# A change to a kernel

A Trainium2 kernel in raw Bass. Each change is traced through the code before it is run; then its result is given, and at the end why.

## The inputs

From the reference program:

~~~python
kernel_name = 'mk_gps_d1_gnn_r8_51a154'
~~~

The reference program's inputs, by name, type and shape:

~~~text
x: float32 [1250, 512]
src: int32 [20000]
dst: int32 [20000]
edge_weight: float32 [20000]
L0_gnn_U: float32 [512, 64]
L0_gnn_s: float32 [64]
L0_gnn_Vt: float32 [64, 512]
L0_gnn_bias: float32 [512]
L0_mix_Wqkv: float32 [1536, 512]
L0_mix_Wout: float32 [512, 512]
L0_mix_bout: float32 [512]
L0_ffn_ln1_g: float32 [512]
L0_ffn_ln1_b: float32 [512]
L0_ffn_Wr: float32 [512, 64]
L0_ffn_codebook: float32 [64, 64]
L0_ffn_W1: float32 [64, 512, 256]
L0_ffn_b1: float32 [64, 256]
L0_ffn_W2: float32 [64, 256, 512]
L0_ffn_b2: float32 [64, 512]
L0_ffn_Ws1: float32 [512, 1024]
L0_ffn_bs1: float32 [1024]
L0_ffn_Ws2: float32 [1024, 512]
L0_ffn_bs2: float32 [512]
L0_ffn_ffln_g: float32 [512]
L0_ffn_ffln_b: float32 [512]
L0_ffn_Wf1: float32 [512, 256]
L0_ffn_bf1: float32 [256]
L0_ffn_Wf2: float32 [256, 512]
L0_ffn_bf2: float32 [512]
~~~

## The kernel

This version passes the check below. Parts that the changes do not touch are left out, as marked.

~~~python
from contextlib import contextmanager
import concourse.bass as bass
from concourse import mybir
F32 = mybir.dt.float32
F16 = mybir.dt.float16
BF16 = mybir.dt.bfloat16
F32R = mybir.dt.float32r
I32 = mybir.dt.int32
U32 = mybir.dt.uint32
ALU = mybir.AluOpType
ACT = mybir.ActivationFunctionType
AX = mybir.AxisListType
N = 1250
D = 512
E_EDGES = 20000
P = 125
NT = N // P
PW = P + 1
KD = D // 128
RANK = 64
HEADS = 8
PAIRS = HEADS // 2
EC = E_EDGES // P
BC = 8
OH_RING = 4
BANK = 512
EPS = 1e-5
NE = 64
DR = 64
DFF = 256
DSH = 1024
SB = DSH // 128
TEMP = 0.7
SHARED_SCALE = 0.25
SLOTS = 64
TILES = (2 * N + (SLOTS - 1) * NE) // SLOTS
GROUPS = [(0, 4), (4, 7), (7, 10)]
PAIR_TILES = TILES // 2
BODY = 6
STEPS = TILES // BODY
UNSURE = -(-(TILES * SLOTS - 2 * N // SLOTS * SLOTS) // N)
STEPS_MIN = 2 * N // (SLOTS * BODY)
W_RING = 8
W_AHEAD = 2
STORE_LAG = 4
EARLY_LOADS = W_RING // 2
RELAY_LAG = 2
W1_COLS = KD * DFF
B1_AT = W1_COLS + 2 * D
W_COLS = B1_AT + 2
SPLIT = {"u": 1, "wqkv": 1 + KD, "wout": 2 + KD, "vt": 3 + KD, "wr": 4 + KD, "ws1": 5 + KD, "ws2": 6 + KD, "wf1": 7 + KD,
         "wf2": 8 + KD}
MADE_NODES, MADE_FILLS, MADE_IDENT, MADE_BEFORE, MADE_IDS, MADE_ZEROS = 1, 6, 7, 8, 12, 13
MADE_NODE_COLS, MADE_EXPERT_IDS, MADE_EDGES = 1, 3, 6
ZEROED_HT, ZEROED_CTX, ZEROED_FFT = 2, 3, 5
TABLE_ENDS, TABLE_BODIES, TABLE_TILES, TABLE_SLOTS = 1, 2, 3, 4
AHEAD = 2
CHUNK_AHEAD = 32
def done(n):
    return n + 1 + AHEAD
def freed(n, ring=2):
    return n + 1 + AHEAD - ring
def tile_done(j):
    return j + 1 + BODY
def tile_freed(j, ring):
    return j + 1 + BODY - ring
def copied(j):
    return j + 2
def slot_of(expert):
    return (expert + EARLY_LOADS) & (W_RING - 1)
class Steps:
    def __init__(self):
        self.n, self.turns = 0, 0
    def one(self):
        self.n += 1
        return 1
    def now(self):
        return self.n + self.turns
    @contextmanager
    def loop(self, it, count, each):
        start, self.turns = self.n, it * each
        yield
        assert self.n == start + each, self.n - start
        self.n, self.turns = start + each * count, 0
class Region:
    def __init__(self, nc, start, end):
        self.nc, self.at, self.end = nc, start, end
    def place(self, name, shape, dtype=F32):
        size = mybir.dt.size(dtype)
        for n in shape[1:]:
            size *= n
        tensor = self.nc.alloc_sbuf_tensor_at(name, shape, dtype, offset=self.at)
        self.at += (size + 31) // 32 * 32
        assert self.at <= self.end, (name, self.at, self.end)
        return tensor
def gps_layer(nc, x, src, dst, edge_weight, u, s, vt, gnn_bias, wqkv_t, wout_t, bout, ln1_g, ln1_b, wr, codebook_t,
# ... lines 97 to 102 left out
    before = keep.place("before", [P, P], BF16)
# ... lines 104 to 141 left out
    q_sb = mid.place("q_sb", [P, NT, D])
    agg_sb = mid.place("agg_sb", [128, NT, PW])
    kv = Region(nc, mid.at, top)
    k_sb = kv.place("k_sb", [P, NT, D])
# ... lines 146 to 149 left out
    wqkv_hi = pe_.place("wqkv_hi", [128, KD, 3 * D], F32R)
    wqkv_lo = pe_.place("wqkv_lo", [128, KD, 3 * D], F32R)
# ... lines 152 to 156 left out
    xnt_hi = [pe_.place(f"xnt_hi{i}", [128, KD, PW], F32R) for i in range(2)]
    xnt_lo = [pe_.place(f"xnt_lo{i}", [128, KD, PW], F32R) for i in range(2)]
# ... lines 159 to 163 left out
    q_exp = [pe_.place(f"q_exp{i}", [P, D]) for i in range(2)]
    q_top = pe_.place("q_top", [P, HEADS])
    q_sum = pe_.place("q_sum", [P, HEADS])
    q_inv = pe_.place("q_inv", [P, HEADS])
    k_top = pe_.place("k_top", [P, D])
# ... lines 169 to 236 left out
    earlier = zone2.place("earlier", [P, NT + 1, NE], BF16)
# ... lines 238 to 280 left out
    bank = [nc.alloc_psum_tensor(f"bank{i}", [128, BANK], F32) for i in range(8)]
    t_rows = nc.dram_tensor("t_rows", (N, RANK), F32, kind="Internal").ap()
    h_rows = nc.dram_tensor("h_rows", (N, D), F32, kind="Internal").ap()
    slot_table = nc.dram_tensor("slot_table", (128 * PAIR_TILES, 1), I32, kind="Internal").ap()
    tile_expert_d = nc.dram_tensor("tile_expert_d", (P, 1), I32, kind="Internal").ap()
    expert_rows = nc.dram_tensor("expert_rows", (TILES * SLOTS, D), F32, kind="Internal").ap()
    def sem(name):
        return nc.alloc_semaphore(name)
    def sems(names):
        return [sem(n) for n in names.split()]
# ... lines 291 to 295 left out
    xn_done, xn_turned, xnt_hi_done, xnt_lo_done, t_mm, t_done = sems(
        "xn_done xn_turned xnt_hi_done xnt_lo_done t_mm t_done")
# ... lines 298 to 301 left out
    q_mm, k_mm, v_mm, q_sub_done, q_exp_done = sems(
        "q_mm k_mm v_mm q_sub_done q_exp_done")
    k_top_done, k_copied, v_copied, agg_closed, agg_copied = sems("k_top_done k_copied v_copied agg_closed agg_copied")
# ... lines 305 to 322 left out
    made, made_dve, dve_step, halves_hi, halves_lo = sems("made made_dve dve_step halves_hi halves_lo")
# ... lines 324 to 351 left out
    WIDE = 112
    def load_tokens(eng, to, of, signal):
        eng.dma_start(to[0:WIDE], of[0:WIDE]).then_inc(signal, 16)
        eng.dma_start(to[WIDE:P], of[WIDE:P]).then_inc(signal, 16)
    def turned(b):
        return bank[b][:, 0:KD * PW].rearrange("p (k c) -> p k c", k=KD)
# ... lines 358 to 391 left out
        for par in range(2):
# ... lines 393 to 416 left out
        def relay(e, turn):
            sp.wait_ge(w_loaded[e], 16 * turn)
            sp.sem_inc(experts_here, 1)
# ... lines 420 to 438 left out
        for par in range(2):
# ... lines 440 to 444 left out
        def keep_hm(t):
            pool.wait_ge(hm_done, t + 1)
            pool.wait_ge(bf2_added, t + 1)
            pool.tensor_tensor(x_sb[:, t, :], x_sb[:, t, :], hmoe[t % 2][:], ALU.add).then_inc(hm_kept, 1)
# ... lines 449 to 500 left out
        def fetch_pair(q, v):
            pool.wait_ge(pair_turned, tile_freed(q, 3))
            pool.tensor_copy(pair_idx[v][:], slot_token[:, bass.ds(q, 1)]).then_inc(pair_index_done, 1)
            pool.wait_ge(table_moved, 16 * (2 + UNSURE))
            pool.wait_ge(pair_index_done, q + 4)
            pool.indirect_dma_start(pair_rows[v][:], None, h_rows,
                                    bass.IndirectOffsetOnAxis(ap=pair_idx[v][:], axis=0)).then_inc(pair_fetched[v], 16)
        def store_pair(q, v):
            for par in range(2):
                j = 2 * q + par
                pool.wait_ge(down_copied, j + 1)
                pool.dma_start(expert_rows[bass.ds(j * SLOTS, SLOTS), :].rearrange("s (h c) -> h s c", h=2),
                               down[v][:, par, :]).then_inc(down_stored[v], 16)
# ... lines 514 to 552 left out
    def _(act):
        for signal in (xnt_hi_done, rows_scaled, rows_hi_done, q_exp_done, k_copied, v_copied,
                       q_tile_done, qT_hi_done, agg_hi_done, hT_hi_done, rT_done, x1_std_done, z_std_done):
            act.sem_inc(signal, AHEAD)
        for signal in (up_act, pairT_done):
            act.sem_inc(signal, BODY)
        act.wait_ge(gnn_loaded, 32)
        act.activation(u_hl[:, :, 0:RANK], u_raw[:], ACT.Copy).then_inc(halves_hi, 1)
        act.wait_ge(moments_done, NT)
        act.wait_ge(made, MADE_FILLS)
        act.activation(std[:], moments[:, :, 1], ACT.Sqrt, bias=eps_col[:]).then_inc(std_done, 1)
        with act.Fori(0, NT // 2) as it:
            for par in range(2):
                t = 2 * it + par
                act.wait_ge(xn_turned, done(t))
                act.wait_ge(t_mm, freed(t))
                act.activation(xnt_hi[par][:, :, 0:P], turned(6 + par)[:, :, 0:P], ACT.Copy).then_inc(xnt_hi_done, 1)
        act.wait_ge(wqkv_loaded, 16)
        for k in range(KD):
            act.activation(wqkv_hi[:, k, :], wqkv_raw[:, k, :], ACT.Copy).then_inc(halves_hi, 1)
        act.wait_ge(halves_lo, SPLIT["wqkv"])
        def scale_rows(batch, half, turn):
            act.wait_ge(gathered[half], 16 * BC * (turn + 1))
            for c in range(BC):
                last = act.activation(rows[half][:, c, :], rows[half][:, c, :], ACT.Copy,
                                      scale=weight_sb[:, bass.ds(batch * BC + c, 1)])
            last.then_inc(rows_scaled, 1)
            act.wait_ge(rows_scaled, done(batch))
            act.wait_ge(chunk_mm, BC * (batch - 1) + CHUNK_AHEAD)
            act.activation(rows_hl[half][:, :, 0:RANK], rows[half][:], ACT.Copy).then_inc(rows_hi_done, 1)
        act.wait_ge(t_mm, done(NT - 1))
        act.wait_ge(edges_loaded, 48)
        act.wait_ge(made_dve, MADE_EDGES)
        with act.Fori(0, NT // 2) as it:
            for par in range(2):
                t = 2 * it + par
                act.wait_ge(xn_turned, done(NT + t))
                act.wait_ge(v_mm, freed(t))
                act.activation(xnt_hi[par][:, :, 0:P], turned(6 + par)[:, :, 0:P], ACT.Copy).then_inc(xnt_hi_done, 1)
                scale_rows(2 * t, 0, t)
                act.wait_ge(q_sub_done, done(t))
                act.activation(q_exp[par][:], q_exp[par][:], ACT.Exp).then_inc(q_exp_done, 1)
                act.wait_ge(k_mm, done(t))
                act.activation(k_sb[:, t, :], bank[4][0:P, :], ACT.Copy).then_inc(k_copied, 1)
                act.wait_ge(v_mm, done(t))
                act.activation(v_sb[:, t, :, 0:128], bank[5][0:P, :].rearrange("p (a c) -> p a c", a=PAIRS),
                               ACT.Copy).then_inc(v_copied, 1)
                scale_rows(2 * t + 1, 1, t)
        act.wait_ge(agg_closed, 1)
        for b, (lo, hi) in enumerate(GROUPS):
            act.activation(agg_sb[:, lo:hi, :], bank[b][:, 0:(hi - lo) * PW].rearrange("p (t c) -> p t c", c=PW),
                           ACT.Copy).then_inc(agg_copied, 1)
        act.wait_ge(wout_loaded, 16)
        act.activation(wout_hi[:], wout_raw[:], ACT.Copy).then_inc(halves_hi, 1)
        act.wait_ge(update_loaded, 144)
        act.activation(vt2_hi[:], vt2_raw[:], ACT.Copy).then_inc(halves_hi, 1)
        act.wait_ge(update_loaded, 144)
        act.activation(wr_hl[:, :, 0:DR], wr_raw[:], ACT.Copy).then_inc(halves_hi, 1)
        with act.Fori(0, NT) as t:
            act.wait_ge(k_sub_done, t + 1)
            act.activation(k_sb[:, t, :], k_sb[:, t, :], ACT.Exp).then_inc(k_exp_done, 1)
        act.wait_ge(ctx_turned, 1)
        act.activation(ctxT_hi[:], bank[5][:, :].rearrange("p (a c) -> p a c", a=PAIRS), ACT.Copy).then_inc(ctxT_hi_done, 1)
        for pair in range(PAIRS):
            act.wait_ge(m_mm, pair + 1)
            act.activation(m_hi[:, pair, :], bank[(3, 4, 6, 7)[pair]][:, :], ACT.Copy).then_inc(m_hi_done, 1)
        with act.Fori(0, NT // 2) as it:
            for par in range(2):
                t = 2 * it + par
                act.wait_ge(q_turned, freed(t))
                act.activation(q_tile[par][:], q_sb[:, t, :], ACT.Copy).then_inc(q_tile_done, 1)
                act.wait_ge(g_mm, freed(t))
                act.activation(agg_hi[par][:], agg_sb[:, t, :], ACT.Copy).then_inc(agg_hi_done, 1)
            for par in range(2):
                t = 2 * it + par
                act.wait_ge(q_turned, done(t))
                act.wait_ge(y_mm, freed(t))
                act.activation(qT_hi[par][:, :, 0:P], turned(7 * par)[:, :, 0:P], ACT.Copy).then_inc(qT_hi_done, 1)
            for par in range(2):
                t = 2 * it + par
                act.wait_ge(x1_moments_done, done(t))
                act.wait_ge(x1_rstd_done, freed(t))
                act.activation(x1_std[par][:], x1_moments[par][:, 1:2], ACT.Sqrt, bias=eps_col[:]).then_inc(x1_std_done, 1)
            for par in range(2):
                t = 2 * it + par
                act.wait_ge(z_var_done, done(t))
                act.wait_ge(z_rstd_done, freed(t))
                act.activation(z_std[par][:], z_var[par][:], ACT.Sqrt, bias=eps_col[:]).then_inc(z_std_done, 1)
            for par in range(2):
                t = 2 * it + par
                act.wait_ge(h_turned, done(t))
                act.activation(hT_hi[:, :, t, 0:P], turned(7 * par)[:, :, 0:P], ACT.Copy).then_inc(hT_hi_done, 1)
            for par in range(2):
                t = 2 * it + par
                act.wait_ge(r_mm, done(t))
                act.wait_ge(l_mm, freed(t))
                act.activation(rT[par][:], bank[3 + par][:, 0:PW], ACT.Copy).then_inc(rT_done, 1)
        act.wait_ge(ws1_loaded, 16)
        act.activation(ws1_hi[:], ws1_raw[:], ACT.Copy).then_inc(halves_hi, 1)
        act.wait_ge(ws2_loaded, 64)
        act.activation(ws2_hi[:], ws2_raw[:], ACT.Copy).then_inc(halves_hi, 1)
        act.wait_ge(gap_done, 1)
        act.activation(gap[:], gap[:], ACT.Exp).then_inc(gap_exp, 1)
        act.wait_ge(ws2_loaded, 64)
        for g, (lo, hi) in enumerate(GROUPS):
# ... lines 658 to 664 left out
            if g == 0:
                act.wait_ge(combine_turned, NT)
                for n, (first, end) in enumerate(GROUPS):
                    act.activation(combineT[:, first:end, :], bank[n][0:NE, 0:128 * (end - first)].rearrange("p (t c) -> p t c", c=128)[:, :, 0:P],
                                   ACT.Copy).then_inc(combineT_done, 1)
        act.wait_ge(wf1_g_done, KD)
        act.activation(wf1_hi[:], wf1_g[:], ACT.Copy).then_inc(halves_hi, 1)
        act.activation(wf2_hi[:], wf2_raw[:], ACT.Copy).then_inc(halves_hi, 1)
        def take_down(j, n, turn):
            v, par = n // 2, n % 2
            act.wait_ge(down_mm, tile_done(j))
            if par == 0:
                act.wait_ge(down_stored[v], 32 * turn)
            act.activation(down[v][:, par, :], bank[6 + par][:, 0:D // 2], ACT.Copy).then_inc(down_copied, 1)
        def turn_pair(q, v):
            act.wait_ge(pair_turned, tile_done(q))
            act.wait_ge(up_mm, tile_freed(2 * q, BODY))
            act.activation(pair_rowsT[v][:], bank[v % 2][:, :].rearrange("p (k c) -> p k c", k=KD), ACT.Copy).then_inc(pairT_done, 1)
        def act_step(it, first=False, final=False):
# ... lines 684 to 698 left out
        def act_skip(it, final=False):
            act.wait_ge(pairT_done, tile_done(BODY // 2 * it))
            act.sem_inc(pairT_done, BODY // 2 - final)
            act.wait_ge(up_act, tile_done(BODY * it - 1))
            act.sem_inc(up_act, BODY)
            act.wait_ge(down_copied, BODY * it - 1)
            act.sem_inc(down_copied, BODY + final)
# ... lines 706 to 708 left out
        act_step(0, first=True)
# ... lines 710 to 719 left out
        for g, (lo, hi) in enumerate(GROUPS):
# ... lines 721 to 736 left out
    def _(dve):
        for signal in (xn_done, xnt_lo_done, t_done, rows_lo_done, q_sub_done, k_top_done, qT_lo_done,
                       agg_lo_done, g_sum_done, y_sum_done, x1_done, x1_parts_done, x1_moments_done, z_var_done, x1_rstd_done, z_done, z_rstd_done,
                       h_done, hT_lo_done, logits_done):
# ... lines 741 to 743 left out
        own = Steps()
# ... lines 745 to 756 left out
        dve.wait_ge(std_done, 1)
        dve.reciprocal(rstd[:], std[:]).then_inc(dve_step, own.one())
        dve.wait_ge(halves_hi, SPLIT["u"])
        dve.tensor_tensor(u_hl[:, :, RANK:2 * RANK], u_raw[:], u_hl[:, :, 0:RANK].bitcast(F32),
                          ALU.subtract).then_inc(halves_lo, 1)
        dve.wait_ge(dve_step, own.now())
        dve.wait_ge(gnn_loaded, 32)
        def normed(t, par, item):
            dve.wait_ge(xn_turned, freed(item))
            dve.tensor_scalar(xn[par][:], x_sb[:, t, :], moments[:, t, 0:1], rstd[:, bass.ds(t, 1)],
                              ALU.subtract, ALU.mult).then_inc(xn_done, 1)
        def xnt_low(par, item):
            dve.wait_ge(xnt_hi_done, done(item))
            dve.tensor_tensor(xnt_lo[par][:, :, 0:P], turned(6 + par)[:, :, 0:P],
                              xnt_hi[par][:, :, 0:P].bitcast(F32), ALU.subtract).then_inc(xnt_lo_done, 1)
        with dve.Fori(0, NT // 2) as it, own.loop(it, NT // 2, 4):
            for par in range(2):
# ... lines 774 to 776 left out
            for par in range(2):
                t = 2 * it + par
                dve.wait_ge(t_mm, done(t))
                dve.tensor_copy(t_sb[:, t, :], bank[4 + par][0:P, 0:RANK]).then_inc(dve_step, own.one())
                dve.wait_ge(dve_step, own.now())
                dve.tensor_tensor(t_sb[:, t, :], t_sb[:, t, :], bank[4 + par][0:P, RANK:2 * RANK], ALU.add).then_inc(dve_step, own.one())
                dve.wait_ge(dve_step, own.now())
                dve.tensor_tensor(t_sb[:, t, :], t_sb[:, t, :], s_row[:], ALU.mult).then_inc(t_done, 1)
        for k in range(KD):
            dve.wait_ge(halves_hi, SPLIT["wqkv"] - KD + k + 1)
            dve.tensor_tensor(wqkv_lo[:, k, :], wqkv_raw[:, k, :], wqkv_hi[:, k, :].bitcast(F32),
                              ALU.subtract).then_inc(halves_lo, 1)
        dve.wait_ge(edges_loaded, 48)
        dve.tensor_copy(src_f[:], src_sb[:]).then_inc(made_dve, 1)
        dve.wait_ge(halves_lo, SPLIT["wqkv"])
        dve.memset(v_sb[:, :, :, 128:130], 1.0).then_inc(made_dve, 1)
        dve.memset(k_top[:], -3.0e38).then_inc(made_dve, 1)
        dve.wait_ge(made_dve, MADE_EDGES)
        dve.wait_ge(agg_opened, 1)
        def onehots(batch, half, first, last):
            for c in range(first, last):
                chunk = batch * BC + c
                dve.wait_ge(chunk_mm, chunk + 1 - OH_RING + CHUNK_AHEAD)
                dve.tensor_scalar(onehot[(half * BC + c) % OH_RING][:], node_of_col[:].rearrange("p t c -> p (t c)"),
                                  src_f[:, bass.ds(chunk, 1)], None, ALU.is_equal).then_inc(onehot_done, 1)
        def rows_low(batch, half):
            dve.wait_ge(rows_hi_done, done(batch))
            dve.tensor_tensor(rows_hl[half][:, :, RANK:2 * RANK], rows[half][:],
                              rows_hl[half][:, :, 0:RANK].bitcast(F32), ALU.subtract).then_inc(rows_lo_done, 1)
        with dve.Fori(0, NT // 2) as it, own.loop(it, NT // 2, 8):
            for par in range(2):
                t = 2 * it + par
                normed(t, par, NT + t)
                rows_low(2 * t, 0)
                onehots(2 * t, 0, 0, 4)
                xnt_low(par, NT + t)
                onehots(2 * t, 0, 4, BC)
                psq = bank[3][0:P, :].rearrange("p (h c) -> p h c", h=HEADS)
                qe = q_exp[par][:].rearrange("p (h c) -> p h c", h=HEADS)
                dve.wait_ge(q_mm, done(t))
                dve.reduce_max(q_top[:], psq, AX.X).then_inc(dve_step, own.one())
                dve.wait_ge(dve_step, own.now())
                dve.tensor_tensor(qe, psq, q_top[:].unsqueeze(2).broadcast_to([P, HEADS, RANK]),
                                  ALU.subtract).then_inc(q_sub_done, 1)
                rows_low(2 * t + 1, 1)
                onehots(2 * t + 1, 1, 0, 3)
                dve.wait_ge(k_mm, done(t))
                dve.wait_ge(k_top_done, freed(t, 1))
                dve.tensor_tensor(k_top[:], k_top[:], bank[4][0:P, :], ALU.max).then_inc(k_top_done, 1)
                dve.wait_ge(q_exp_done, done(t))
                dve.reduce_sum(q_sum[:], qe, AX.X).then_inc(dve_step, own.one())
                dve.wait_ge(dve_step, own.now())
                dve.reciprocal(q_inv[:], q_sum[:]).then_inc(dve_step, own.one())
                dve.wait_ge(dve_step, own.now())
                dve.tensor_tensor(q_sb[:, t, :].rearrange("p (h c) -> p h c", h=HEADS), qe,
                                  q_inv[:].unsqueeze(2).broadcast_to([P, HEADS, RANK]), ALU.mult).then_inc(dve_step, own.one())
                onehots(2 * t + 1, 1, 3, BC)
        dve.wait_ge(agg_closed, 1)
        dve.wait_ge(k_top_turned, 1)
        dve.reduce_max(k_top_col[:], turned(6)[:, :, 0:P], AX.X).then_inc(dve_step, own.one())
        dve.wait_ge(dve_step, own.now())
        dve.tensor_copy(k_top_wide[:], k_top_col[:].unsqueeze(2).broadcast_to([128, PAIRS, P])).then_inc(k_top_wide_done, 1)
        dve.wait_ge(k_copied, done(NT - 1))
        dve.wait_ge(k_top_back, 1)
        with dve.Fori(0, NT) as t:
            dve.tensor_tensor(k_sb[:, t, :], k_sb[:, t, :], bank[7][0:P, :], ALU.subtract).then_inc(k_sub_done, 1)
        dve.wait_ge(halves_hi, SPLIT["wout"])
        dve.tensor_tensor(wout_lo[:], wout_raw[:], wout_hi[:].bitcast(F32), ALU.subtract).then_inc(halves_lo, 1)
        dve.wait_ge(halves_hi, SPLIT["vt"])
        dve.tensor_tensor(vt2_lo[:], vt2_raw[:], vt2_hi[:].bitcast(F32), ALU.subtract).then_inc(halves_lo, 1)
        dve.wait_ge(halves_hi, SPLIT["wr"])
        dve.tensor_tensor(wr_hl[:, :, DR:2 * DR], wr_raw[:], wr_hl[:, :, 0:DR].bitcast(F32),
                          ALU.subtract).then_inc(halves_lo, 1)
        dve.wait_ge(ctx_mm, PAIRS)
        dve.wait_ge(zeroed, ZEROED_CTX)
        for pair in range(PAIRS):
            at = 132 * (pair % 2)
            dve.reciprocal(k_inv[:, pair:pair + 1], bank[3 + pair // 2][:, at + 128:at + 129]).then_inc(dve_step, own.one())
        dve.wait_ge(dve_step, own.now())
        for pair in range(PAIRS):
            at = 132 * (pair % 2)
            for h in range(2):
                part = slice(64 * h, 64 * (h + 1))
                dve.tensor_scalar(ctx[part, pair, part], bank[3 + pair // 2][part, at + 64 * h:at + 64 * (h + 1)],
                                  k_inv[part, pair:pair + 1], None, ALU.mult).then_inc(ctx_done, 1)
        dve.wait_ge(ctxT_hi_done, 1)
        dve.tensor_tensor(ctxT_lo[:], bank[5][:, :].rearrange("p (a c) -> p a c", a=PAIRS), ctxT_hi[:].bitcast(F32),
                          ALU.subtract).then_inc(ctxT_lo_done, 1)
        for pair in range(PAIRS):
            dve.wait_ge(m_hi_done, pair + 1)
            dve.tensor_tensor(m_lo[:, pair, :], bank[(3, 4, 6, 7)[pair]][:, :], m_hi[:, pair, :].bitcast(F32),
                              ALU.subtract).then_inc(m_lo_done, 1)
        dve.wait_ge(update_loaded, 144)
        dve.wait_ge(xb_done, NT)
        with dve.Fori(0, NT // 2) as it, own.loop(it, NT // 2, 2):
            tiles = [(par, 2 * it + par) for par in range(2)]
            for par, t in tiles:
                dve.wait_ge(agg_hi_done, done(t))
                dve.tensor_tensor(agg_lo[par][:], agg_sb[:, t, :], agg_hi[par][:].bitcast(F32),
                                  ALU.subtract).then_inc(agg_lo_done, 1)
            for par, t in tiles:
                dve.wait_ge(qT_hi_done, done(t))
                dve.tensor_tensor(qT_lo[par][:, :, 0:P], turned(7 * par)[:, :, 0:P],
                                  qT_hi[par][:, :, 0:P].bitcast(F32), ALU.subtract).then_inc(qT_lo_done, 1)
            for par, t in tiles:
                dve.wait_ge(g_mm, done(t))
                dve.tensor_tensor(mixed[par][:], bank[3 + par][0:P, :], bias_row[:], ALU.add).then_inc(g_sum_done, 1)
            for par, t in tiles:
                dve.wait_ge(y_mm, done(t))
                dve.wait_ge(g_sum_done, done(t))
                dve.scalar_tensor_tensor(mixed[par][:], mixed[par][:], 0.0, bank[1 + par][0:P, :],
                                         ALU.max, ALU.add).then_inc(y_sum_done, 1)
            for par, t in tiles:
                dve.wait_ge(y_sum_done, done(t))
                dve.wait_ge(res_done, freed(t))
                dve.tensor_tensor(x1[par][:], mixed[par][:], x_sb[:, t, :], ALU.add).then_inc(x1_done, 1)
            for par, t in tiles:
# ... lines 894 to 899 left out
            for par, t in tiles:
                dve.wait_ge(x1_std_done, done(t))
                dve.reciprocal(x1_rstd[par][:], x1_std[par][:]).then_inc(x1_rstd_done, 1)
            for par, t in tiles:
                dve.wait_ge(x1_rstd_done, done(t))
                dve.tensor_scalar(z_var[par][:], x1_moments[par][:, 1:2], x1_rstd[par][:], x1_rstd[par][:],
                                  ALU.mult, ALU.mult).then_inc(z_var_done, 1)
            for par, t in tiles:
                dve.tensor_scalar(z[par][:], x1[par][:], x1_moments[par][:, 0:1], x1_rstd[par][:],
                                  ALU.subtract, ALU.mult).then_inc(z_done, 1)
            for par, t in tiles:
                dve.wait_ge(z_std_done, done(t))
# ... lines 912 to 1025 left out
        for g, (lo, hi) in enumerate(GROUPS):
# ... lines 1027 to 1050 left out
        def expert_of(j):
            return dve.value_load(tile_expert_row[0:1, bass.ds(j, 1)], min_val=0, max_val=NE - 1)
        def copy_weights(j, n, expert):
            dve.wait_ge(experts_here, expert + 1)
            dve.wait_ge(down_mm, tile_freed(j, BODY))
            dve.tensor_copy(w_tile[n][:], w_ring[:, bass.ds(slot_of(expert), 1), :].rearrange("p a c -> p (a c)")).then_inc(w_copied, 1)
        def dve_tiles(it, last):
            for n in range(BODY):
                j = BODY * it + n
                par = n % 2
                more = not (last and n + W_AHEAD >= BODY)
                if more:
                    expert = expert_of(j + W_AHEAD)
                dve.wait_ge(up_mm, tile_done(j))
                dve.wait_ge(up_turned, tile_freed(j, 2))
                dve.tensor_copy(up[par][:], bank[2 + par][:, 0:128]).then_inc(up_copied, 1)
                if more:
                    copy_weights(j + W_AHEAD, (n + W_AHEAD) % BODY, expert)
        def dve_skip(it, copies):
            dve.wait_ge(up_copied, tile_done(BODY * it - 1))
            dve.sem_inc(up_copied, BODY)
            dve.wait_ge(w_copied, copied(BODY * it + W_AHEAD - 1))
            dve.sem_inc(w_copied, copies)
# ... lines 1074 to 1086 left out
        for g, (lo, hi) in enumerate(GROUPS):
            for t in range(lo, hi):
# ... lines 1089 to 1106 left out
                dve.tensor_scalar(ff_in[par][:], hmoe[par][:], hm_moments[par][:, 0:1], hm_rstd[par][:],
                                  ALU.subtract, ALU.mult).then_inc(ff_in_done, 1)
                dve.wait_ge(ffT_hi_done, t + 1)
                dve.tensor_tensor(ffT_lo[:, :, t - lo, 0:P], turned(par)[:, :, 0:P],
                                  ffT_hi[:, :, t - lo, 0:P].bitcast(F32), ALU.subtract).then_inc(ffT_lo_done, 1)
            width = (hi - lo) * PW
            for half in range(2):
# ... lines 1114 to 1119 left out
                dve.tensor_tensor(ff_hT_lo[:, half, 0:width], ff_h[half][:, 0:width],
                                  ff_hT_hi[:, half, 0:width].bitcast(F32), ALU.subtract).then_inc(ff_h_lo_done, 1)
            for t in range(lo, hi):
                dve.wait_ge(ff_down, t + 1)
# ... lines 1124 to 1128 left out
    def _(pe):
        for signal in (xn_turned, t_mm, q_mm, k_mm, v_mm, q_turned, g_mm, y_mm, h_turned, r_mm, l_mm):
            pe.sem_inc(signal, AHEAD)
        for signal in (pair_turned, up_mm, up_turned, down_mm):
            pe.sem_inc(signal, BODY)
        pe.sem_inc(chunk_mm, CHUNK_AHEAD)
        def turn(tile, to, signal):
            for k in range(KD):
                last = pe.transpose(turned(to)[:, k, 0:P], tile[:, 128 * k:128 * (k + 1)], ident[0:P, 0:P])
            last.then_inc(signal, 1)
        def turn_x(par, item):
            pe.wait_ge(xn_done, done(item))
            pe.wait_ge(xnt_lo_done, freed(item))
            turn(xn[par], 6 + par, xn_turned)
        def product(to, terms, signal):
            for i, (a, b) in enumerate(terms):
                last = pe.matmul(to, a, b, start=(i == 0), stop=(i == len(terms) - 1))
            last.then_inc(signal, 1)
        def split_terms(a_hi, a_lo, b_hi, b_lo, blocks):
            terms = []
            for k in range(blocks):
                terms += [(a_hi(k), b_hi(k)), (a_hi(k), b_lo(k)), (a_lo(k), b_hi(k))]
            return terms
        pe.wait_ge(made, MADE_IDENT)
        pe.wait_ge(halves_lo, SPLIT["u"])
        with pe.Fori(0, NT // 2) as it:
            for par in range(2):
                turn_x(par, 2 * it + par)
            for par in range(2):
                t = 2 * it + par
                pe.wait_ge(xnt_lo_done, done(t))
                pe.wait_ge(t_done, freed(t))
                product(bank[4 + par][0:P, 0:2 * RANK],
                        [(half[par][:, k, 0:P], u_hl[:, k, :]) for k in range(KD) for half in (xnt_hi, xnt_lo)], t_mm)
        pe.wait_ge(made, MADE_ZEROS)
        agg = [bank[b][:, 0:(hi - lo) * PW] for b, (lo, hi) in enumerate(GROUPS)]
        for b, (lo, hi) in enumerate(GROUPS):
            last = pe.matmul(agg[b], zero_w[:], onehot[0][:, lo * PW:hi * PW], start=True, stop=False,
                             skip_group_check=True)
        last.then_inc(agg_opened, 1)
        def sum_edges(batch, half, first, last_c):
            pe.wait_ge(rows_lo_done, done(batch))
            for c in range(first, last_c):
                pe.wait_ge(onehot_done, batch * BC + c + 1)
                for b, (lo, hi) in enumerate(GROUPS):
                    last = pe.matmul(agg[b], rows_hl[half][:, c, :],
                                     onehot[(half * BC + c) % OH_RING][:, lo * PW:hi * PW],
                                     start=False, stop=False, skip_group_check=True)
                last.then_inc(chunk_mm, 1)
        pe.wait_ge(halves_lo, SPLIT["wqkv"])
        pe.wait_ge(t_done, done(NT - 1))
        with pe.Fori(0, NT // 2) as it:
            for par in range(2):
                t = 2 * it + par
                turn_x(par, NT + t)
                sum_edges(2 * t, 0, 0, 4)
                pe.wait_ge(xnt_lo_done, done(NT + t))
                for part, (signal, readers) in enumerate(((q_mm, (q_sub_done,)), (k_mm, (k_top_done, k_copied)),
                                                          (v_mm, (v_copied,)))):
                    for reader in readers:
                        pe.wait_ge(reader, freed(t, 1))
                    cols = slice(D * part, D * (part + 1))
                    product(bank[3 + part][0:P, :],
                            split_terms(lambda k: xnt_hi[par][:, k, 0:P], lambda k: xnt_lo[par][:, k, 0:P],
                                        lambda k: wqkv_hi[:, k, cols], lambda k: wqkv_lo[:, k, cols], KD), signal)
                sum_edges(2 * t, 0, 4, BC)
                sum_edges(2 * t + 1, 1, 0, BC)
        for b, (lo, hi) in enumerate(GROUPS):
            last = pe.matmul(agg[b], zero_w[:], onehot[0][:, lo * PW:hi * PW], start=False, stop=True,
                             skip_group_check=True)
        last.then_inc(agg_closed, 1)
        pe.wait_ge(k_top_done, done(NT - 1))
        pe.wait_ge(xnt_lo_done, done(2 * NT - 1))
        turn(k_top, 6, k_top_turned)
        pe.wait_ge(k_top_wide_done, 1)
        for k in range(PAIRS):
            last = pe.transpose(bank[7][0:P, 128 * k:128 * (k + 1)], k_top_wide[:, k, :], ident[:])
        last.then_inc(k_top_back, 1)
        pe.wait_ge(v_copied, done(NT - 1))
        pe.wait_ge(q_sub_done, done(NT - 1))
        for pair in range(PAIRS):
            at = 132 * (pair % 2)
            for t in range(NT):
                pe.wait_ge(k_exp_done, t + 1)
                last = pe.matmul(bank[3 + pair // 2][:, at:at + 130], k_sb[:, t, 128 * pair:128 * (pair + 1)],
                                 v_sb[:, t, pair, :], start=(t == 0), stop=(t == NT - 1))
            last.then_inc(ctx_mm, 1)
        pe.wait_ge(ctx_done, 2 * PAIRS)
# ... lines 1217 to 1230 left out
        with pe.Fori(0, NT // 2) as it:
            tiles = [(par, 2 * it + par) for par in range(2)]
            for par, t in tiles:
                pe.wait_ge(q_tile_done, done(t))
                pe.wait_ge(hT_lo_done, freed(t))
                turn(q_tile[par], 7 * par, q_turned)
            for par, t in tiles:
                pe.wait_ge(agg_lo_done, done(t))
                pe.wait_ge(g_sum_done, freed(t))
                pe.wait_ge(rT_done, freed(t))
                product(bank[3 + par][0:P, :], [(agg_hi[par][:, 0:P], vt2_hi[:]), (agg_hi[par][:, 0:P], vt2_lo[:]),
                                                (agg_lo[par][:, 0:P], vt2_hi[:])], g_mm)
            for par, t in tiles:
                pe.wait_ge(qT_lo_done, done(t))
                pe.wait_ge(y_sum_done, freed(t))
                product(bank[1 + par][0:P, :],
                        split_terms(lambda k: qT_hi[par][:, k, 0:P], lambda k: qT_lo[par][:, k, 0:P],
# ... lines 1248 to 1255 left out
            for par, t in tiles:
                pe.wait_ge(rT_done, done(t))
                pe.wait_ge(logits_done, freed(t))
                product(bank[5 + par][0:P, 0:NE], [(rT[par][:, 0:P], codebook2[:])], l_mm)
        def shared_up_products(g):
            lo, hi = GROUPS[g]
            for fb in range(SB):
                n = g * SB + fb
                if n >= 2:
                    pe.wait_ge(shared_act, n - 1)
                cols = slice(128 * fb, 128 * (fb + 1))
                product(bank[3 + fb % 2][:, 0:(hi - lo) * PW],
                        split_terms(lambda k: ws1_hi[:, k, cols], lambda k: ws1_lo[:, k, cols],
                                    lambda k: hT_hi[:, k, lo:hi, :].rearrange("p t c -> p (t c)"),
                                    lambda k: hT_lo[:, k, lo:hi, :].rearrange("p t c -> p (t c)"), KD), shared_up)
        def shared_down_products(g):
            lo, hi = GROUPS[g]
            pe.wait_ge(shared_lo_done, (g + 1) * SB)
            for t in range(lo, hi):
                if t >= 2:
                    pe.wait_ge(shared_done, t - 1)
                cols = slice((t - lo) * PW, (t - lo) * PW + P)
                product(bank[5 + t % 2][0:P, :],
                        split_terms(lambda k: shared_hT_hi[:, k, cols], lambda k: shared_hT_lo[:, k, cols],
                                    lambda k: ws2_hi[:, k, :], lambda k: ws2_lo[:, k, :], SB)
                        + [(combineT[:, t, :], b2_sb[:])], shared_down)
# ... lines 1282 to 1291 left out
        for g, (lo, hi) in enumerate(GROUPS):
# ... lines 1293 to 1307 left out
        def turn_pair(q, v, turn):
            pe.wait_ge(pair_fetched[v], 16 * (turn + 1))
            pe.wait_ge(pairT_done, tile_freed(q, 1 if v == 0 else 2))
            for k in range(KD):
                last = pe.transpose(bank[v % 2][:, 128 * k:128 * (k + 1)], pair_rows[v][:, 128 * k:128 * (k + 1)], ident[:])
            last.then_inc(pair_turned, 1)
# ... lines 1314 to 1327 left out
        def up_transpose(j, par):
            pe.wait_ge(up_copied, tile_done(j))
            pe.wait_ge(up_act, tile_freed(j, 2))
            pe.transpose(bank[4 + par][:, 0:128], up[par][:], ident[:]).then_inc(up_turned, 1)
        def down_products(j, n, turn):
            par = n % 2
            pe.wait_ge(up_act, tile_done(j))
            pe.wait_ge(down_copied, turn)
            for k in range(2):
                for half in range(2):
                    last = pe.matmul(bank[6 + par][SLOTS * half:SLOTS * (half + 1), 0:D // 2], upT[par][:, k, :],
                                     w_tile[n][:, W1_COLS + k * D + half * (D // 2):W1_COLS + k * D + (half + 1) * (D // 2)],
                                     start=(k == 0), stop=(k == 1), skip_group_check=True)
            last.then_inc(down_mm, 1)
        def pe_step(it, first=False, last=False):
            for n in range(BODY):
                j = BODY * it + n
                up_products(it, n)
                if n % 2 and not (last and n == BODY - 1):
                    v = (n + 1) // 2
                    turn_pair(3 * it + v, v % 3, it + v // 3)
                if not (first and n < 1):
                    up_transpose(j - 1, (n - 1) % 2)
                if not (first and n < 2):
                    down_products(j - 2, (n - 2) % BODY, j - 3 if not (first and n < 4) else 0)
        def pe_skip(it):
            pe.wait_ge(up_turned, tile_done(BODY * it - 2))
            pe.sem_inc(up_turned, BODY)
            pe.wait_ge(down_mm, tile_done(BODY * it - 3))
            pe.sem_inc(down_mm, BODY)
# ... lines 1358 to 1360 left out
        pe_step(0, first=True)
# ... lines 1362 to 1380 left out
        for g, (lo, hi) in enumerate(GROUPS):
# ... lines 1382 to 1405 left out
_ORDER = ["x", "src", "dst", "edge_weight", "u", "s", "vt", "gnn_bias", "wqkv_t", "wout_t", "bout", "ln1_g", "ln1_b",
# ... lines 1407 to 1410 left out
    def col(v):
        return v.reshape(-1, 128).T
# ... lines 1413 to 1429 left out
def kernel(**inputs):
# ... lines 1431 to 1436 left out
    for name in _ORDER:
        a = np.ascontiguousarray(laid[name])
        arrays[f"in_{name}"] = a
        args.append(nc.dram_tensor(f"in_{name}", a.shape, mybir.dt.from_np(a.dtype), kind="ExternalInput").ap())
    args.append(nc.dram_tensor("result", (N, D), F32, kind="ExternalOutput").ap())
# ... lines 1442 to 1445 left out
~~~

## The check

Each version is built for the chip and then run in the instruction-level simulator with its race detector on. The run must end, and the outputs must be finite and agree with the reference within bounds. A version can fail by a data race, a semaphore race, a deadlock, NaN or inf, wrong values, a read of memory that it has not written, or a refusal by the build. The simulator fills memory that was never written with NaN and refuses most reads of bytes that still belong to an earlier tile. The race detector takes semaphore waits and drains, with what follows from them, as order. Queue order serves between TensorE's matmuls and transposes, except in the row-tile case below; on another engine it does not order a compute instruction's write after an earlier compute instruction's read, whatever the distance. It also counts as data races, when nothing orders them, two engines on one PSUM bank and 32-partition quadrant, reads included; two matmuls from different row tiles of one tiling mode into one bank and quadrant; and two Pool instructions in which different Q7 cores both read or both write the same 16 partitions, the cores being counted from each operand's start partition. A wait on an engine's compute instruction covers its earlier compute instructions. Most reads of SBUF or PSUM bytes last written under another tensor's name are refused, padding included.

## Change 1, to the kernel above

~~~diff
--- before.py
+++ after.py
@@ -583,21 +583,31 @@
         act.wait_ge(t_mm, done(NT - 1))
         act.wait_ge(edges_loaded, 48)
         act.wait_ge(made_dve, MADE_EDGES)
-        with act.Fori(0, NT // 2) as it:
+        def xnt_high(t, par):
+            act.wait_ge(xn_turned, done(NT + t))
+            act.wait_ge(v_mm, freed(t))
+            act.activation(xnt_hi[par][:, :, 0:P], turned(6 + par)[:, :, 0:P], ACT.Copy).then_inc(xnt_hi_done, 1)
+        def act_tiles(it, final=False):
             for par in range(2):
                 t = 2 * it + par
-                act.wait_ge(xn_turned, done(NT + t))
-                act.wait_ge(v_mm, freed(t))
-                act.activation(xnt_hi[par][:, :, 0:P], turned(6 + par)[:, :, 0:P], ACT.Copy).then_inc(xnt_hi_done, 1)
-                scale_rows(2 * t, 0, t)
+                more = not (final and par)
+                scale_rows(2 * t + 1, 1, t)
                 act.wait_ge(q_sub_done, done(t))
                 act.activation(q_exp[par][:], q_exp[par][:], ACT.Exp).then_inc(q_exp_done, 1)
+                if more:
+                    xnt_high(t + 1, 1 - par)
                 act.wait_ge(k_mm, done(t))
                 act.activation(k_sb[:, t, :], bank[4][0:P, :], ACT.Copy).then_inc(k_copied, 1)
+                if more:
+                    scale_rows(2 * t + 2, 0, t + 1)
                 act.wait_ge(v_mm, done(t))
                 act.activation(v_sb[:, t, :, 0:128], bank[5][0:P, :].rearrange("p (a c) -> p a c", a=PAIRS),
                                ACT.Copy).then_inc(v_copied, 1)
-                scale_rows(2 * t + 1, 1, t)
+        xnt_high(0, 0)
+        scale_rows(0, 0, 0)
+        with act.Fori(0, NT // 2 - 1) as it:
+            act_tiles(it)
+        act_tiles(NT // 2 - 1, final=True)
         act.wait_ge(agg_closed, 1)
         for b, (lo, hi) in enumerate(GROUPS):
             act.activation(agg_sb[:, lo:hi, :], bank[b][:, 0:(hi - lo) * PW].rearrange("p (t c) -> p t c", c=PW),
@@ -803,34 +813,50 @@
             dve.wait_ge(rows_hi_done, done(batch))
             dve.tensor_tensor(rows_hl[half][:, :, RANK:2 * RANK], rows[half][:],
                               rows_hl[half][:, :, 0:RANK].bitcast(F32), ALU.subtract).then_inc(rows_lo_done, 1)
-        with dve.Fori(0, NT // 2) as it, own.loop(it, NT // 2, 8):
+        def softmax_q_start(t, par):
+            psq = bank[3][0:P, :].rearrange("p (h c) -> p h c", h=HEADS)
+            dve.wait_ge(q_mm, done(t))
+            dve.reduce_max(q_top[:], psq, AX.X).then_inc(dve_step, own.one())
+            dve.wait_ge(dve_step, own.now())
+            dve.tensor_tensor(q_exp[par][:].rearrange("p (h c) -> p h c", h=HEADS), psq,
+                              q_top[:].unsqueeze(2).broadcast_to([P, HEADS, RANK]), ALU.subtract).then_inc(q_sub_done, 1)
+        def softmax_q_end(t, par):
+            qe = q_exp[par][:].rearrange("p (h c) -> p h c", h=HEADS)
+            dve.wait_ge(q_exp_done, done(t))
+            dve.reduce_sum(q_sum[:], qe, AX.X).then_inc(dve_step, own.one())
+            dve.wait_ge(dve_step, own.now())
+            dve.reciprocal(q_inv[:], q_sum[:]).then_inc(dve_step, own.one())
+            dve.wait_ge(dve_step, own.now())
+            dve.tensor_tensor(q_sb[:, t, :].rearrange("p (h c) -> p h c", h=HEADS), qe,
+                              q_inv[:].unsqueeze(2).broadcast_to([P, HEADS, RANK]), ALU.mult).then_inc(dve_step, own.one())
+        def dve_edge_tiles(it, final=False):
             for par in range(2):
                 t = 2 * it + par
-                normed(t, par, NT + t)
-                rows_low(2 * t, 0)
-                onehots(2 * t, 0, 0, 4)
-                xnt_low(par, NT + t)
-                onehots(2 * t, 0, 4, BC)
-                psq = bank[3][0:P, :].rearrange("p (h c) -> p h c", h=HEADS)
-                qe = q_exp[par][:].rearrange("p (h c) -> p h c", h=HEADS)
-                dve.wait_ge(q_mm, done(t))
-                dve.reduce_max(q_top[:], psq, AX.X).then_inc(dve_step, own.one())
-                dve.wait_ge(dve_step, own.now())
-                dve.tensor_tensor(qe, psq, q_top[:].unsqueeze(2).broadcast_to([P, HEADS, RANK]),
-                                  ALU.subtract).then_inc(q_sub_done, 1)
-                rows_low(2 * t + 1, 1)
-                onehots(2 * t + 1, 1, 0, 3)
-                dve.wait_ge(k_mm, done(t))
-                dve.wait_ge(k_top_done, freed(t, 1))
-                dve.tensor_tensor(k_top[:], k_top[:], bank[4][0:P, :], ALU.max).then_inc(k_top_done, 1)
-                dve.wait_ge(q_exp_done, done(t))
-                dve.reduce_sum(q_sum[:], qe, AX.X).then_inc(dve_step, own.one())
-                dve.wait_ge(dve_step, own.now())
-                dve.reciprocal(q_inv[:], q_sum[:]).then_inc(dve_step, own.one())
-                dve.wait_ge(dve_step, own.now())
-                dve.tensor_tensor(q_sb[:, t, :].rearrange("p (h c) -> p h c", h=HEADS), qe,
-                                  q_inv[:].unsqueeze(2).broadcast_to([P, HEADS, RANK]), ALU.mult).then_inc(dve_step, own.one())
-                onehots(2 * t + 1, 1, 3, BC)
+                more = not (final and par)
+                for c in range(2 * BC):
+                    onehots(2 * t + c // BC, c // BC, c % BC, c % BC + 1)
+                    if c == 1 and more:
+                        normed(t + 1, 1 - par, NT + t + 1)
+                    if c == 5:
+                        rows_low(2 * t + 1, 1)
+                    if c == 8:
+                        softmax_q_start(t, par)
+                    if c == 11 and more:
+                        xnt_low(1 - par, NT + t + 1)
+                    if c == 12:
+                        softmax_q_end(t, par)
+                    if c == 13:
+                        dve.wait_ge(k_top_done, freed(t, 1))
+                        dve.wait_ge(k_copied, done(t))
+                        dve.tensor_tensor(k_top[:], k_top[:], k_sb[:, t, :], ALU.max).then_inc(k_top_done, 1)
+                    if c == 14 and more:
+                        rows_low(2 * t + 2, 0)
+        normed(0, 0, NT)
+        xnt_low(0, NT)
+        rows_low(0, 0)
+        with dve.Fori(0, NT // 2 - 1) as it, own.loop(it, NT // 2 - 1, 8):
+            dve_edge_tiles(it)
+        dve_edge_tiles(NT // 2 - 1, final=True)
         dve.wait_ge(agg_closed, 1)
         dve.wait_ge(k_top_turned, 1)
         dve.reduce_max(k_top_col[:], turned(6)[:, :, 0:P], AX.X).then_inc(dve_step, own.one())
@@ -1177,22 +1203,37 @@
                 last.then_inc(chunk_mm, 1)
         pe.wait_ge(halves_lo, SPLIT["wqkv"])
         pe.wait_ge(t_done, done(NT - 1))
-        with pe.Fori(0, NT // 2) as it:
+        def project(t, par, part, first, end):
+            signal, readers = ((q_mm, (q_sub_done,)), (k_mm, (k_copied,)), (v_mm, (v_copied,)))[part]
+            if first == 0 and end > 0:
+                for reader in readers:
+                    pe.wait_ge(reader, freed(t, 1))
+            cols = slice(D * part, D * (part + 1))
+            terms = split_terms(lambda k: xnt_hi[par][:, k, 0:P], lambda k: xnt_lo[par][:, k, 0:P],
+                                lambda k: wqkv_hi[:, k, cols], lambda k: wqkv_lo[:, k, cols], KD)
+            for i in range(first, end):
+                last = pe.matmul(bank[3 + part][0:P, :], terms[i][0], terms[i][1], start=(i == 0), stop=(i == len(terms) - 1),
+                                 skip_group_check=True)
+                if i == len(terms) - 1:
+                    last.then_inc(signal, 1)
+        def pe_edge_tiles(it, final=False):
             for par in range(2):
                 t = 2 * it + par
-                turn_x(par, NT + t)
-                sum_edges(2 * t, 0, 0, 4)
                 pe.wait_ge(xnt_lo_done, done(NT + t))
-                for part, (signal, readers) in enumerate(((q_mm, (q_sub_done,)), (k_mm, (k_top_done, k_copied)),
-                                                          (v_mm, (v_copied,)))):
-                    for reader in readers:
-                        pe.wait_ge(reader, freed(t, 1))
-                    cols = slice(D * part, D * (part + 1))
-                    product(bank[3 + part][0:P, :],
-                            split_terms(lambda k: xnt_hi[par][:, k, 0:P], lambda k: xnt_lo[par][:, k, 0:P],
-                                        lambda k: wqkv_hi[:, k, cols], lambda k: wqkv_lo[:, k, cols], KD), signal)
-                sum_edges(2 * t, 0, 4, BC)
-                sum_edges(2 * t + 1, 1, 0, BC)
+                for c in range(2 * BC):
+                    sum_edges(2 * t + c // BC, c // BC, c % BC, c % BC + 1)
+                    begin, end = 3 * 3 * KD * c // (2 * BC), 3 * 3 * KD * (c + 1) // (2 * BC)
+                    for part in range(3):
+                        at = 3 * KD * part
+                        lo, hi = max(begin - at, 0), min(end - at, 3 * KD)
+                        if lo < hi:
+                            project(t, par, part, lo, hi)
+                    if c == BC - 1 and not (final and par):
+                        turn_x(1 - par, NT + t + 1)
+        turn_x(0, NT)
+        with pe.Fori(0, NT // 2 - 1) as it:
+            pe_edge_tiles(it)
+        pe_edge_tiles(NT // 2 - 1, final=True)
         for b, (lo, hi) in enumerate(GROUPS):
             last = pe.matmul(agg[b], zero_w[:], onehot[0][:, lo * PW:hi * PW], start=False, stop=True,
                              skip_group_check=True)
~~~

### Trace

1. The hunks, in order.
- ACT: `xnt_high(0, 0)` and `scale_rows(0, 0, 0)` are peeled off, the loop runs 4 trips, and a final trip follows. Order per tile: scale(2t+1), exp(t), xnt_high(t+1), k copy(t), scale(2t+2), v copy(t). Touches banks 4, 5, 6, 7, `xnt_hi`, `rows`, `rows_hl`.
- DVE: the same peeling, with work placed by chunk c. The `k_top` max reads `k_sb[:, t, :]` in place of `bank[4]` and waits on `k_copied` in place of `k_mm`.
- PE: 36 projection matmuls are spread over 16 chunks into banks 3, 4, 5. `turn_x(t+1)` comes after c=7. `k_top_done` leaves the readers of bank 4.

2. PE schedule. `begin = 36*c // 16` gives 0, 2, 4, 6, 9, 11, 13, 15, 18, 20, 22, 24, 27, 29, 31, 33, and the last end is 36. Q terms 0..11 cover c=0..5, so `q_mm` rises at c=5. K terms 12..23 run from c=5 (lo 0, hi 1) to c=10. V terms 24..35 run from c=11 to c=15. Each term is issued once, and `start` is set only at i=0. The Trainium skill, PSUM — Partial Sum Buffer, states that a first matmul clears written-bits only in the bank that holds its output, and that matmuls complete in program order. The open `agg` groups sit in banks 0 to 2, so no group clears another's bits.

3. Counts. done(n) = n+3, freed(n) = n+1, freed(n,1) = n+2. Items 10 to 19 are normed, turned and split once each: item 10 is peeled, and t=9 has `more` false. Batches 0 to 19 are scaled in rising order on ACT and lowered in rising order on DVE (0, then 1 at c=5, 2 at c=14). `own.one()` is called once in `softmax_q_start` and three times in `softmax_q_end`: 8 per trip, matching `own.loop(it, 4, 8)`. The final trip continues from start+32. `scale_rows(2*t+2, 0, t+1)` keeps turn = batch // 2, as before.

4. Can the queues block in a cycle? The ring wait `chunk + 1 - OH_RING + CHUNK_AHEAD` lets onehot c follow PE chunk c-4. For tile 0:
- DVE c=1, `normed` of item 11, needs turn 9, long finished.
- DVE c=5, `rows_low(1)`, needs ACT's scale(1). Its wait `chunk_mm >= 32` is the initial value. For t=1, batch 3 needs 48, the 16 chunks of tile 0, which PE has issued by then.
- DVE c=8 needs `q_mm` from PE c=5, which needs only onehot 5.
- PE's turn after c=7 needs `xn_done` of item 11 (DVE c=1) and `xnt_lo_done` of item 9.
- DVE c=11, `xnt_low`, needs ACT's `xnt_high(1, 1)`, behind exp(0), which needs DVE c=8. PE c=8 needs `rows_low(1)` and onehot 8, both earlier on DVE.
- DVE c=13 needs `k_copied` for t=0: `k_mm` comes at PE c=10, which needs onehot 10.
- DVE c=14, `rows_low(2)`, needs scale(2), which waits for `chunk_mm >= 40`, PE chunk 7.
- PE tile 1: Q needs `q_sub_done` >= 3 (DVE c=8), K needs `k_copied` >= 3, V needs `v_copied` >= 3. ACT issues v copy(0) after scale(2) and before scale(3).

Every wait points backward. In the last tile scale(19) needs 176, which is 144 chunks, the end of tile 8. The gathers behind `gathered` are in lines left out; batch order is unchanged.

5. Banks 6 and 7. Tile 0 turns item 11 into bank 7 under `pe.wait_ge(xnt_lo_done, freed(item))` = 12, the low half of item 9. That DVE read waited on `xnt_hi_done` of item 9, so both readers have finished. ACT reads after `xn_turned`, DVE after `xnt_hi_done`, so the three engines take the bank in turn. `xn[1]` is rewritten under `xn_turned >= freed(11)`, the turn of item 9.

6. Is `xnt_hi[1-par]` overwritten while PE reads it? `xnt_high(t+1)` waits `v_mm >= freed(t+1)` = t+2, the V product of tile t-1, the last reader of that parity. For t=0 the value 2 is initial, and `act.wait_ge(t_mm, done(NT - 1))` covers the first-phase readers. `xnt_lo` is written after `xnt_hi_done` and inherits this order. PE reads both under `xnt_lo_done >= done(NT + t)`.

7. Banks 3, 4, 5 with `k_top_done` removed. DVE no longer touches bank 4 in this loop, so ACT's copy is its only reader: it follows `k_mm` and precedes the next K start through `k_copied`. For t=0, `pe.wait_ge(t_done, done(NT - 1))` covers the first-phase reads of banks 4 and 5. Bank 3 is read by DVE alone, and `q_sub_done` closes it. ACT and DVE no longer share bank 4.

8. The new read of `k_sb[:, t, :]`. ACT writes it under that name, and `dve.wait_ge(k_copied, done(t))` orders the read. Shapes are [125, 512] fp32, both inputs in SBUF from partition 0, so the same quadrant. The copy is exact, so the maximum is unchanged. Is the later in-place subtract into `k_sb` ordered after these reads? `dve.wait_ge(k_top_turned, 1)` follows PE's turn, which follows `pe.wait_ge(k_top_done, done(NT - 1))` = 12, the tenth max. That chain orders the write, and ACT's Exp follows `k_sub_done`.

9. Same-engine reuse on DVE. The Trainium skill, VectorE: DVE Perf Modes, warns that the DRAIN does not make a same-engine read-after-write safe, and the check does not take queue order on this engine as ordering a write after an earlier read, so each reuse needs a wait or an explicit drain.
- `q_top` written at tile t after the subtract of t-1: `q_mm` of t follows PE's wait on `q_sub_done` of t-1.
- `q_sum`, `q_inv`, `q_exp[par]`: the `dve_step` wait after `reduce_max` of tile t counts the final multiply of t-1, and so all before it.
- `rows_hl[half]` low columns: `rows_hi_done` follows ACT's `chunk_mm` wait for batch-2.
- `rows[half]` refills belong to lines left out.
- `k_top`: `k_top_done >= t+2`.

10. Semaphores. Each one changed keeps a single producing engine and the same total, with increments in rising item order, so each wait value names one increment. The repeated `rows_lo_done` wait per chunk asks for the same value. The Python conditions use only `c`, `par` and `final`, all static, and `k_sb[:, t, :]` was already indexed by a loop value on DVE. No allocation is added.

11. Weighing. No cycle, unordered access or changed value was found in the printed lines. The riskiest new access is the early overwrite of `xnt_hi[1 - par]` during tile t's matmuls, closed by `act.wait_ge(v_mm, freed(t))` inside `xnt_high`. Next is the read of `k_sb`, closed by `dve.wait_ge(k_copied, done(t))`. The remaining doubt lies in the gather loop that is left out. The version is expected to pass.

Verdict before the run: it passes the check (chance of passing: 80 in 100).

### Result

The version passed the check.

## Why change 1 passed

A near version failed with a data race:

~~~text
PsumBankConflict: PSUM bank conflict (core 0): DVE READ(bank4) and the earlier Activation READ(bank4) both use PSUM bank 4, partitions 0-31, and nothing orders them: the earlier instruction is Activation instruction #38 and engine DVE is only synchronized with Activation instructions through #37.
Prior Instruction I-1449 : ACT Activation out=[dt.float32@k_sb_92_set:R[Activation_tmp_1447][[5120, 125], [1, 512]]] in=[dt.float32@bank4_set:[[512, 125], [1, 512]], 0, 1, 0] func=ActivationFunctionType.Copy  update:S[k_copied]++1
[cut]
~~~

From that version to this one:

~~~diff
--- before.py
+++ after.py
@@ -847,7 +847,7 @@
                         softmax_q_end(t, par)
                     if c == 13:
-                        dve.wait_ge(k_mm, done(t))
                         dve.wait_ge(k_top_done, freed(t, 1))
-                        dve.tensor_tensor(k_top[:], k_top[:], bank[4][0:P, :], ALU.max).then_inc(k_top_done, 1)
+                        dve.wait_ge(k_copied, done(t))
+                        dve.tensor_tensor(k_top[:], k_top[:], k_sb[:, t, :], ALU.max).then_inc(k_top_done, 1)
                     if c == 14 and more:
                         rows_low(2 * t + 2, 0)
@@ -1205,5 +1205,5 @@
         pe.wait_ge(t_done, done(NT - 1))
         def project(t, par, part, first, end):
-            signal, readers = ((q_mm, (q_sub_done,)), (k_mm, (k_top_done, k_copied)), (v_mm, (v_copied,)))[part]
+            signal, readers = ((q_mm, (q_sub_done,)), (k_mm, (k_copied,)), (v_mm, (v_copied,)))[part]
             if first == 0 and end > 0:
                 for reader in readers:
~~~

The rule comes from the Trainium skill, PSUM — Partial Sum Buffer, and the message agrees with it: two engines may not use one bank and quadrant unordered, even when both only read.

In the kernel before the change, ACT's copy `act.activation(k_sb[:, t, :], bank[4][0:P, :], ACT.Copy)` and DVE's max both read bank 4 after `k_mm`. A chain ordered them: DVE's `rows_low(2 * t + 1, 1)` waited on `rows_hi_done`, raised by `scale_rows(2 * t + 1, 1, t)`, which ACT issued after the copy.

The change moves that `scale_rows` ahead of the copy, and the chain is gone. In the near version the max at `c == 13` still reads `bank[4]`, under `k_mm` and `k_top_done` alone. The latest ACT instruction that DVE has waited for is `xnt_high(t + 1, 1 - par)`, through `xnt_low` at `c == 11`, directly before the copy. This likely is the #37 of the message, with I-1449, the copy that raises `k_copied`, as #38.

This version reads `k_sb[:, t, :]` in SBUF after `dve.wait_ge(k_copied, done(t))`. ACT is then the sole reader of bank 4 in the loop, and PE's wait on `k_copied` holds back the next K product. On the chip: not run.

The trace in hindsight. Steps 7 and 8 decided it: bank 4 has one reader, and `k_copied` orders the `k_sb` read. Two phrases are false, both harmless. Step 4, "needs only onehot 5": PE also needs `xnt_lo_done` at 13 and `rows_lo_done` at 3, both met by the peeled calls. Step 10, "only `c`, `par` and `final`": `lo < hi`, `first == 0` and `i == len(terms) - 1` are conditions too, all static. Step 11 ranked `xnt_hi` first, while the near version failed on bank 4, and no step named the lost `rows_hi_done` chain. Steps 4 and 9 left the gathers and `rows[half]` refills to left-out lines; the simulator pass settles that doubt for the check.

To carry over. When software pipelining reorders an engine's instructions, list each PSUM bank that two engines read and find the wait that orders the reads, since it may have been an indirect wait on a later instruction that has now moved ahead. A shared wait on the matmul's semaphore does not order the two readers against each other.
